# A change to a kernel

A Trainium2 kernel in Tile for eight cores. Each change is traced through the code before it is run; then its result is given, and at the end why.

## The inputs

From the reference program:

~~~python
kernel_name = 'mk_xattn_ffn_d1_seqx_r8_167d5c'
~~~

The reference program's inputs, by name, type and shape, before any split over the cores:

~~~text
x: bfloat16 [32, 128, 128]
ctx_1024: bfloat16 [32, 128, 128]
L0_xattn_Wq: bfloat16 [128, 128]
L0_xattn_bq: bfloat16 [128]
L0_xattn_Wk: bfloat16 [128, 128]
L0_xattn_bk: bfloat16 [128]
L0_xattn_Wv: bfloat16 [128, 128]
L0_xattn_bv: bfloat16 [128]
L0_xattn_Wo: bfloat16 [128, 128]
L0_xattn_bo: bfloat16 [128]
L0_ffn_w_g: bfloat16 [8, 128]
L0_ffn_c_fc: bfloat16 [8, 128, 512]
L0_ffn_c_proj: bfloat16 [8, 512, 128]
~~~

## The kernel

This version passes the check below.

~~~python
import concourse.bass as bass
import concourse.tile as tile
from concourse import mybir
from concourse.masks import make_identity, make_upper_triangular
F32 = mybir.dt.float32
I32 = mybir.dt.int32
BF = mybir.dt.bfloat16
H = mybir.dt.float16
ALU = mybir.AluOpType
ACTF = mybir.ActivationFunctionType
AX = mybir.AxisListType
ET = mybir.EngineType
NB = 4
E = 8
CAP = 1280.0
GROUPS = [list(range(8))]
RSQ8 = 8.0 ** -0.5
DEN_MAX = 1e30
NR = 5
ORDER = """
jk:3:3 st:0 jk:3:1 tc:0:0 jk:3:2 wkm tce:0:A pw:0 st:1 km:0:1 km:1:2 ap:0
pw:1 vm:0:3 kme:0:V tx:0:0 kme:1:A txe:0:V ve:0:A tc:1:1 ap:1 qm:0:2 xb jk:0:2
R qe:0:A tx:1:0 tce:1:V jk:3:2 txe:1:V sx:1:0:0 ones sx:0:0:1 upper km:3:3 km:2:2
qm:1:1 kme:3:V vm:1:0 pm0 perm sx:1:1:0 kme:2:V wgt:3 wge qe:1:V sx:0:1:1 ve:1:V
jk:3:3 ltri sx:3:1:0 av:1:2 jk:0:2 nr:1 sx:2:0:1 sel av:0:3 ct:1:1 jk:0:1 nr:0
sx:2:1:0 jk:2:2 cte:1 ct:0:0 wo:1:2 sx:3:0:1 cte:0 xe:1 wo:0:3 jk:1:2 xe:0 av:2:1
s2:0 jk:3:3 nr:2 av:3:0 pw2:0 jk:3:2 nr:3 ct:2:2 jk:3:3 x1h:0 a2:0 ct:3:3
jk:1:2 cte:3 t2:0:1 cte:2 wo:3:0 fl t2e:0:A wo:2:3 xe:2 lgm:0:2 ur:2:0 xe:3
s2:1 flm:1 ur:1:1 jk:0:4 rt:0 pw2:1 ur:3:0 sq:2:V x1h:1 jk:2:2 a2:1 ur:7:1
fle sq:1:V t2:1:3 jk:2:2 ur:6:0 t2e:1:V sq:3:V lgm:1:0 jk:2:2 rt:1 ur:8:1 jk:2:2
sq:7:V ur:12:0 IF:2 jk:2:3 sq:8:V lr:1 cm:3 dw:2:0 lre cme d1 dw:3
sq:12:V cc sq:6:P ex ur:4:1 d2 ur:11:0 dw:12:1 gr dw:8:3 sq:4:P ur:9:1
dw:6:2 sc:1 dw:7 sq:11:V ur:0:0 sq:9:V ur:14:1 dw:4:0 sc:3 dw:9 sq:0:V ai:1:2
ur:5:0 sc:4 ur:13:1 sq:14:V dw:0:3 dw:1 sq:5:V ac:4 ur:10:0 sc:0 dw:5 sq:13:V
ai:0:3 ac:0 sc:2 ac:1 dw:13 sq:10:V ur:15:1 sc:6 dw:10:0 ac:2 dw:11 ac:3
sq:15:V dw:14:1 em:0 sc:5 dw:15 ac:5 sc:7 ac:6 jk:3:2 ac:7 em:1
"""
def input_shard_spec():
    ax = ("core_a", "core_b", "hbm")
    return {"x": (ax, None, None), "ctx_1024": (ax, None, None)}
def kernel(tc, ins, outs):
    nc = tc.nc
    V, S, G, T = nc.vector, nc.scalar, nc.gpsimd, nc.tensor
    out = outs[0][:]
    ins = {k: v[:] for k, v in ins.items()}
    from contextlib import ExitStack
    with ExitStack() as es:
        es.enter_context(tc.manual_schedule(engines={ET.PE, ET.Activation, ET.DVE, ET.Pool}))
        cst = es.enter_context(tc.tile_pool(name="cst", bufs=1))
        wk = es.enter_context(tc.tile_pool(name="wk", bufs=2))
        ffp = es.enter_context(tc.tile_pool(name="ffp", bufs=3))
        ps = es.enter_context(tc.tile_pool(name="ps", bufs=1, space=bass.MemoryType.PSUM))
        def bank(k, dt=F32):
            return ps.tile([128, 512 if dt == F32 else 1024], dt, tag=f"b{k}", bufs=1, name=f"b{k}")
        def big(k):
            return ps.tile([128, 1024], F32, tag=f"big{k}", bufs=1, name=f"big{k}")
        def act_copy(o, i):
            S.activation(out=o, in_=i, func=ACTF.Copy)
        def dve_copy(o, i):
            V.tensor_copy(out=o, in_=i)
        copy = {"A": act_copy, "V": dve_copy}
        x = cst.tile([128, NB, 128], BF, name="x")
        ctx = cst.tile([128, NB, 128], BF, name="ctx")
        xr = ins["x"].rearrange("b p c -> p b c")
        cr = ins["ctx_1024"].rearrange("b p c -> p b c")
        wts, bia = {}, {}
        def ldw(n, eng):
            t = cst.tile([128, 128], BF, name="w" + n)
            eng.dma_start(out=t[:], in_=ins["L0_xattn_" + n])
            wts[n] = t
        def ldb(n, eng):
            t = cst.tile([128, 1], BF, name="b" + n)
            eng.dma_start(out=t[:], in_=ins["L0_xattn_" + n].rearrange("(p o) -> p o", o=1))
            bia[n] = t
        nc.sync.dma_start(out=x[:, 0:2, :], in_=xr[:, 0:2, :])
        nc.scalar.dma_start(out=ctx[:, 0:2, :], in_=cr[:, 0:2, :])
        ldw("Wk", nc.sync)
        ldw("Wq", nc.scalar)
        nc.sync.dma_start(out=x[:, 2:4, :], in_=xr[:, 2:4, :])
        nc.sync.dma_start(out=ctx[:, 2:4, :], in_=cr[:, 2:4, :])
        ldb("bq", nc.scalar)
        ldw("Wv", nc.sync)
        ldb("bv", nc.sync)
        ldw("Wo", nc.sync)
        bo = cst.tile([128, 128], BF, name="bo")
        nc.sync.dma_start(out=bo[:], in_=ins["L0_xattn_bo"].partition_broadcast(128))
        wg = cst.tile([8, 128], BF, name="wg")
        nc.sync.dma_start(out=wg[:], in_=ins["L0_ffn_w_g"])
        wfc = cst.tile([128, E, 512], BF, name="wfc")
        wpj = cst.tile([128, E, 4, 128], BF, name="wpj")
        for e0 in (0, 4):
            nc.sync.dma_start(out=wfc[:, e0:e0 + 4, :], in_=ins["L0_ffn_c_fc"][e0:e0 + 4].rearrange("e c f -> c e f"))
            nc.sync.dma_start(
                out=wpj[:, e0:e0 + 4, :, :],
                in_=ins["L0_ffn_c_proj"][e0:e0 + 4].rearrange("e (p j) c -> p e j c", j=4),
            )
        jkt = cst.tile([128, 512], BF, name="jkt")
        V.memset(jkt[:], 0.5)
        identb = cst.tile([128, 128], BF, name="identb")
        make_identity(nc, identb[:])
        mh = cst.tile([128, 2], F32, name="mh")
        G.memset(mh[:], -0.5)
        cmask = cst.tile([128, 4, 4, 4, 8], BF, name="cmask")
        V.memset(cmask[:], 0.0)
        for m in range(4):
            V.memset(cmask[:, m, :, m, :], 1.0)
        ident = cst.tile([128, 128], H, name="ident")
        V.tensor_copy(out=ident[:], in_=identb[:])
        vaug = cst.tile([128, NB, 16, 9], BF, name="vaug")
        G.memset(vaug[:], 1.0)
        def flat(ap):
            return ap.rearrange("p b t -> p (b t)")
        hs = [slice(0, 2), slice(2, 4)]
        def persistent(name, shape, dt):
            return cst.tile([128] + shape, dt, name=name)
        ctxT = persistent("ctxT", [NB, 128], BF)
        xn = persistent("xn", [NB, 128], H)
        xnT = persistent("xnT", [NB, 128], H)
        Km = persistent("Km", [NB, 4, 128], H)
        QT = persistent("QT", [NB, 128], H)
        Wkm = persistent("Wkm", [4, 128], BF)
        xb = persistent("xb", [NB, 128], F32)
        x1 = persistent("x1", [NB, 128], F32)
        x1h = persistent("x1h", [NB, 128], H)
        xn2 = persistent("xn2", [NB, 128], H)
        xn2T = persistent("xn2T", [NB, 128], H)
        lg = persistent("lg", [NB, E], F32)
        t8 = persistent("t8", [NB, E], F32)
        ria = persistent("ria", [NB, 16], F32)
        ones = persistent("ones", [128], H)
        ut = persistent("ut", [128], H)
        us = persistent("us", [128], H)
        sel = persistent("sel", [4, 128], H)
        R = persistent("R", [32], F32)
        wgT = persistent("wgT", [8], H)
        perm = persistent("perm", [2, 2, 128], H)
        ltc = persistent("ltc", [8, 8], F32)
        lt = persistent("lt", [8], F32)
        pm = persistent("pm", [16, 2, 8], F32)
        oh = persistent("oh", [NB, 2, E], H)
        w = persistent("w", [NB, E], F32)
        ohf = [oh[:, t].rearrange("p k e -> p (k e)") for t in range(NB)]
        ec = persistent("ec", [8, 16], F32)
        rk = persistent("rk", [NB, 16], F32)
        wo = persistent("wo", [NB, 2, E], F32)
        dd = persistent("dd", [NB], F32)
        ex = persistent("ex", [NB], F32)
        pp = persistent("pp", [NB, 2], F32)
        cnt = persistent("cnt", [16], F32)
        every = [persistent(f"every{h}", [8, 256], BF) for h in range(2)]
        outv = out.rearrange("b s c -> (b s) c").rearrange("(r h p i) c -> h p r (i c)", r=8, h=2, i=2)
        t_ = {}
        def ln_stats(src, key):
            mv = cst.tile([128, 2, 2], F32, name=key + "mv")
            sts = []
            for i in range(2):
                st = cst.tile([128, 6], F32, name=f"{key}st{i}")
                V.bn_stats(out=st[:], in_=src[:, i, :])
                sts.append(st)
            for i in range(2):
                V.bn_aggr(out=mv[:, i, :], in_=sts[i][:])
            rs = cst.tile([128, 2], F32, name=key + "rs")
            V.tensor_scalar_add(out=rs[:], in0=mv[:, :, 1], scalar1=1e-5)
            t_[key] = (mv, rs)
        def ln_pow(key):
            G.tensor_tensor(out=t_[key][1][:], in0=t_[key][1][:], in1=mh[:], op=ALU.pow)
        def ln_apply(src, dst, key):
            mv, rs = t_[key]
            for i in range(2):
                V.tensor_scalar(out=dst[:, i, :], in0=src[:, i, :], scalar1=mv[:, i, 0:1], scalar2=rs[:, i:i + 1],
                                op0=ALU.subtract, op1=ALU.mult)
        def transposes(key, k, src, dt):
            t_[key] = pt = bank(k, dt)
            for i in range(2):
                T.transpose(out=pt[:, i * 128:(i + 1) * 128], in_=src[:, i, :], identity=(identb if dt == BF else ident)[:])
        def wkm():
            V.tensor_tensor(out=Wkm[:], in0=wts["Wk"][:].unsqueeze(1).to_broadcast([128, 4, 128]),
                            in1=cmask[:].rearrange("p m j n d -> p m (j n d)"), op=ALU.mult)
        def km(b, k):
            t_[f"km{b}"] = pk = bank(k)
            for m in range(4):
                T.matmul(out=pk[:, m * 128:(m + 1) * 128], lhsT=Wkm[:, m, :], rhs=ctxT[:, b, :], start=True, stop=True)
        def qm(h, k):
            t_[f"qm{h}"] = pq = bank(k)
            T.matmul(out=pq[:, 0:256], lhsT=wts["Wq"][:], rhs=flat(xnT[:, hs[h], :]), start=True, stop=True)
        def qe(h, e):
            pq = t_[f"qm{h}"]
            if e == "A":
                S.activation(out=flat(QT[:, hs[h], :]), in_=pq[:, 0:256], func=ACTF.Identity, bias=bia["bq"][:])
            else:
                V.tensor_scalar(out=flat(QT[:, hs[h], :]), in0=pq[:, 0:256], scalar1=bia["bq"][:], scalar2=None, op0=ALU.add)
        def vm(h, k):
            t_[f"vm{h}"] = pv = bank(k)
            for i in range(2):
                T.matmul(out=pv[:, i * 128:(i + 1) * 128], lhsT=ctxT[:, 2 * h + i, :], rhs=wts["Wv"][:], start=True, stop=True)
        def ve(h, e):
            copy[e](vaug[:, hs[h], :, 0:8], t_[f"vm{h}"][:, 0:256].rearrange("p (b h d) -> p b h d", b=2, h=16))
        def sx(b, jp, k):
            if f"E{b}" not in t_:
                t_[f"E{b}"] = wk.tile([128, 16, 128], BF, name="Et", bufs=3)
            s = big(k)
            for m in range(4):
                for j in (2 * jp, 2 * jp + 1):
                    r = slice(32 * j, 32 * j + 32)
                    T.matmul(out=s[:, (j % 2) * 512 + m * 128:(j % 2) * 512 + m * 128 + 128], lhsT=Km[r, b, m, :],
                             rhs=QT[r, b, :], start=True, stop=True)
            S.activation(out=t_[f"E{b}"][:, 8 * jp:8 * jp + 8, :], in_=s[:].rearrange("p (h q) -> p h q", h=8),
                         func=ACTF.Exp, scale=RSQ8)
        def heads(a):
            return a[:, 0:144].rearrange("p (h d) -> p h d", h=16)
        def av(b, k):
            t_[f"av{b}"] = a = bank(k)
            for h in range(16):
                T.matmul(out=heads(a)[:, h, :], lhsT=t_[f"E{b}"][:, h, :], rhs=vaug[:, b, h, :], start=True, stop=True)
        def normalise(a, ri, cn):
            V.reciprocal(out=ri, in_=heads(a)[:, :, 8])
            V.tensor_tensor(out=cn.rearrange("p (h d) -> p h d", h=16), in0=heads(a)[:, :, 0:8],
                            in1=ri.unsqueeze(2).to_broadcast([128, 16, 8]), op=ALU.mult)
        def nr(b):
            t_[f"cn{b}"] = cn = wk.tile([128, 128], H, name="cn")
            normalise(t_[f"av{b}"], ria[:, b, :], cn[:])
        def ct(b, k):
            t_[f"ct{b}"] = p = bank(k, H)
            T.transpose(out=p[:, 0:128], in_=t_[f"cn{b}"][:], identity=ident[:])
        def cte(b):
            t_[f"cT{b}"] = cT = wk.tile([128, 128], H, name="cT")
            V.tensor_scalar(out=cT[:], in0=t_[f"ct{b}"][:, 0:128], scalar1=bia["bv"][:], scalar2=None, op0=ALU.add)
        def wom(b, k):
            t_[f"wo{b}"] = po = bank(k)
            T.matmul(out=po[:, 0:128], lhsT=t_[f"cT{b}"][:], rhs=wts["Wo"][:], start=True, stop=True)
        def xe(b):
            V.tensor_tensor(out=x1[:, b, :], in0=t_[f"wo{b}"][:, 0:128], in1=xb[:, b, :], op=ALU.add)
        def lgm(h, k):
            t_[f"lg{h}"] = pl = bank(k)
            tv = flat(xn2T[:, hs[h], :]).rearrange("p (t i) -> p i t", i=2)
            for i in range(2):
                T.matmul(out=pl[:, i * 8:i * 8 + 8], lhsT=tv[:, i, :], rhs=wgT[:], start=True, stop=True)
        def rt(h):
            bs = hs[h]
            V.tensor_copy(out=lg[:, bs, :].rearrange("p b e -> p (b e)"), in_=t_[f"lg{h}"][:, 0:16])
            for i in range(2):
                V.max(out=t8[:, 2 * h + i, :], in_=lg[:, 2 * h + i, :])
            V.tensor_tensor(out=oh[:, bs, 0, :], in0=lg[:, bs, :], in1=t8[:, bs, 0:1].to_broadcast([128, 2, E]), op=ALU.is_equal)
            ge = wk.tile([128, 2, E], H, name="ge")
            V.tensor_tensor(out=ge[:], in0=lg[:, bs, :], in1=t8[:, bs, 1:2].to_broadcast([128, 2, E]), op=ALU.is_ge)
            V.tensor_tensor(out=oh[:, bs, 1, :], in0=ge[:], in1=oh[:, bs, 0, :], op=ALU.subtract)
        def fl():
            dn = wk.tile([128, NB, 16], F32, name="dn")
            V.reciprocal(out=dn[:], in_=ria[:])
            V.tensor_tensor(out=dn[:], in0=dn[:], in1=ria[:], op=ALU.max)
            mx = wk.tile([128, 1], F32, name="mx")
            V.tensor_reduce(out=mx[:], in_=dn[:], axis=AX.XY, op=ALU.max)
            t_["fl"] = f = wk.tile([128, 1], H, name="fl")
            V.tensor_scalar(out=f[:], in0=mx[:], scalar1=DEN_MAX, scalar2=None, op0=ALU.is_gt)
        def flm(k):
            t_["flp"] = pf = bank(k)
            T.matmul(out=pf[:, 0:1], lhsT=ones[:], rhs=t_["fl"][:], start=True, stop=True)
        def fle():
            t_["fi"] = fi = wk.tile([128, 1], I32, name="fi")
            V.tensor_copy(out=fi[:], in_=t_["flp"][:, 0:1])
        def cm(k):
            t_["cm"] = pc = bank(k)
            for t in range(NB):
                T.matmul(out=pc[:, 0:16], lhsT=ones[:], rhs=ohf[t], start=(t == 0), stop=(t == NB - 1))
        def cme():
            V.tensor_copy(out=cnt[:], in_=t_["cm"][:, 0:16])
        def cc():
            with tc.collective(replica_groups=GROUPS, shared_outs=[ec[:]], sems=1) as c:
                (recv,) = c.sems
                inc = c.remote_dma_broadcast_einops(ec[:], cnt[:], remote_sem=recv, repeat="R p f -> S p R f")
                c.wait_inc(recv, inc, acquire=[ec[:]])
        def lr(k):
            t_["lr"] = pr = bank(k)
            for hb in range(2):
                for i in range(2):
                    o = pr[:, (2 * hb + i) * 16:(2 * hb + i) * 16 + 16]
                    mats = [(ones, t) for t in range(2 * hb)] + [(ut, 2 * hb), (ut if i else us, 2 * hb + 1)]
                    for n, (l, t) in enumerate(mats):
                        T.matmul(out=o, lhsT=l[:], rhs=ohf[t], start=(n == 0), stop=(n == len(mats) - 1))
        def lre():
            V.tensor_copy(out=rk[:].rearrange("p b k -> p (b k)"), in_=t_["lr"][:, 0:64])
        def d1():
            V.tensor_tensor(out=dd[:], in0=t8[:, :, 1], in1=t8[:, :, 0], op=ALU.subtract)
        def exq():
            S.activation(out=ex[:], in_=dd[:], func=ACTF.Exp)
        def d2():
            V.tensor_scalar(out=dd[:], in0=ex[:], scalar1=1.0, scalar2=None, op0=ALU.add)
            V.reciprocal(out=pp[:, :, 0], in_=dd[:])
            V.tensor_tensor(out=pp[:, :, 1], in0=ex[:], in1=pp[:, :, 0], op=ALU.mult)
            V.tensor_tensor(out=wo[:], in0=oh[:], in1=pp[:].unsqueeze(3).to_broadcast([128, NB, 2, E]), op=ALU.mult)
        def gr():
            V.tensor_tensor(out=pm[:, :, 0, :], in0=ec[:].rearrange("p r k -> p k r"),
                            in1=lt[:].unsqueeze(1).to_broadcast([128, 16, 8]), op=ALU.mult)
            V.tensor_copy(out=pm[:, 8:16, 1, :], in_=ec[:, :, 0:8].rearrange("p r k -> p k r"))
            off = wk.tile([128, 16], F32, name="off")
            V.tensor_reduce(out=off[:], in_=pm[:], axis=AX.XY, op=ALU.add)
            V.tensor_tensor(out=rk[:], in0=rk[:], in1=off[:].unsqueeze(1).to_broadcast([128, NB, 16]), op=ALU.add)
            V.scalar_tensor_tensor(out=rk[:], in0=rk[:], scalar=CAP, in1=wo[:].rearrange("p b k e -> p b (k e)"),
                                   op0=ALU.is_le, op1=ALU.mult)
            V.tensor_tensor(out=w[:], in0=rk[:, :, 0:8], in1=rk[:, :, 8:16], op=ALU.add)
        A, rs_, yds, scs, accs = {}, {}, {}, {}, {}
        ups, sqs = [], []
        def ur(u, k):
            hb, e = divmod(u, 8)
            h = big(k)
            for j in range(4):
                T.matmul(out=h[:, j * 256:(j + 1) * 256], lhsT=wfc[:, e, j::4], rhs=flat(xn2T[:, hs[hb], :]),
                         start=True, stop=True)
            rs_[u] = r = ffp.tile([128, 1024], BF, name=f"r{u % NR}", bufs=1)
            ups.append(u)
            S.activation(out=r[:], in_=h[:], func=ACTF.Relu)
        def sq(u, e):
            A[u] = a = cst.tile([128, 4, 256], BF, name=f"A{u}")
            sqs.append(u)
            {"V": V, "P": G}[e].tensor_tensor(out=a[:].rearrange("p j t -> p (j t)"), in0=rs_[u][:], in1=rs_[u][:], op=ALU.mult)
        def dw(u, k=None):
            hb, e = divmod(u, 8)
            if u % 2 == 0:
                yds[u // 2] = bank(k)
            yd = yds[u // 2]
            for i in range(2):
                c0 = ((e % 2) * 2 + i) * 128
                for j in range(4):
                    T.matmul(out=yd[:, c0:c0 + 128], lhsT=A[u][:, j, i::2], rhs=wpj[:, e, j, :], start=(j == 0), stop=(j == 3))
        def sc(p):
            hb, q = divmod(p, 4)
            scs[p] = s = ffp.tile([128, 2, 2, 128], BF, name="sc")
            V.tensor_tensor(out=s[:], in0=yds[p][:].rearrange("p (e b c) -> p e b c", e=2, b=2),
                            in1=w[:, hs[hb], 2 * q:2 * q + 2].rearrange("p b e -> p e b").unsqueeze(3).to_broadcast([128, 2, 2, 128]),
                            op=ALU.mult)
        def ai(hb, k):
            accs[hb] = acc = bank(k)
            for i in range(2):
                for bb in range(2):
                    T.matmul(out=acc[:, i * 128:(i + 1) * 128], lhsT=perm[:, i, bb, :], rhs=x1h[:, 2 * hb + bb, :],
                             start=(i == 0 and bb == 0), stop=False, skip_group_check=True)
        def ac(p):
            for z in range(2):
                T.matmul(out=accs[p // 4][:, 0:256], lhsT=identb[:], rhs=scs[p][:, z].rearrange("p b c -> p (b c)"),
                         start=False, stop=(p % 4 == 3 and z == 1), skip_group_check=True)
        def em(hb):
            mine = cst.tile([128, 256], BF, name=f"mine{hb}")
            S.activation(out=mine[:], in_=accs[hb][:, 0:256], func=ACTF.Copy)
            with tc.collective(replica_groups=GROUPS, shared_outs=[every[hb][:]], sems=1) as c:
                (recv,) = c.sems
                inc = c.remote_dma_broadcast_einops(every[hb][:], mine[:], remote_sem=recv, repeat="R p f -> S p R f")
                c.wait_inc(recv, inc, acquire=[every[hb][:]])
            nc.sync.dma_start(out=outv[hb], in_=every[hb][:])
        def slow(k):
            Et = wk.tile([128, 16, 128], BF, name="EtS", bufs=1)
            NM = wk.tile([128, 4, 32], H, name="NM", bufs=1)
            mT = wk.tile([128, 128], H, name="mT", bufs=1)
            ri = wk.tile([128, 16], F32, name="riS", bufs=1)
            cn = wk.tile([128, 128], H, name="cnS", bufs=1)
            cT = wk.tile([128, 128], H, name="cTS", bufs=1)
            Qs = wk.tile([128, 128], H, name="Qs", bufs=1)
            Ks = wk.tile([128, 4, 128], H, name="Ks", bufs=1)
            Vs = wk.tile([128, 16, 9], BF, name="Vs", bufs=1)
            with tc.For_i(0, NB, 1) as b:
                one = bass.ds(b, 1)
                V.tensor_copy(out=Qs[:], in_=QT[:, one, :].rearrange("p o q -> p (o q)"))
                V.tensor_copy(out=Ks[:].rearrange("p m k -> p (m k)"), in_=Km[:, one, :, :].rearrange("p o m k -> p (o m k)"))
                V.tensor_copy(out=Vs[:].rearrange("p h d -> p (h d)"), in_=vaug[:, one, :, :].rearrange("p o h d -> p (o h d)"))
                V.memset(NM[:], 0.0)
                for j in range(4):
                    s = bank(k)
                    r = slice(32 * j, 32 * j + 32)
                    T.matmul(out=s[:], lhsT=Qs[r, :], rhs=Ks[r, :, :].rearrange("p m k -> p (m k)"), start=True, stop=True)
                    V.tensor_reduce(out=NM[:, j, 0:4], in_=s[:].rearrange("p (m k) -> p m k", m=4), axis=AX.X, op=ALU.max,
                                    negate=True)
                mt = bank(k, H)
                T.transpose(out=mt[:, 0:128], in_=NM[:].rearrange("p j m -> p (j m)"), identity=ident[:])
                V.tensor_copy(out=mT[:], in_=mt[:, 0:128])
                for j in range(4):
                    s = bank(k)
                    r = slice(32 * j, 32 * j + 32)
                    for m in range(4):
                        o = s[:, m * 128:m * 128 + 128]
                        T.matmul(out=o, lhsT=Ks[r, m, :], rhs=Qs[r, :], start=True, stop=False)
                        T.matmul(out=o, lhsT=sel[r, m, :], rhs=mT[r, :], start=False, stop=True)
                    S.activation(out=Et[:, 4 * j:4 * j + 4, :], in_=s[:].rearrange("p (h q) -> p h q", h=4), func=ACTF.Exp,
                                 scale=RSQ8)
                a = bank(k)
                for h in range(16):
                    T.matmul(out=heads(a)[:, h, :], lhsT=Et[:, h, :], rhs=Vs[:, h, :], start=True, stop=True)
                normalise(a, ri[:], cn[:])
                c = bank(k, H)
                T.transpose(out=c[:, 0:128], in_=cn[:], identity=ident[:])
                V.tensor_scalar(out=cT[:], in0=c[:, 0:128], scalar1=bia["bv"][:], scalar2=None, op0=ALU.add)
                po = bank(k)
                T.matmul(out=po[:, 0:128], lhsT=cT[:], rhs=wts["Wo"][:], start=True, stop=True)
                V.tensor_tensor(out=x1[:, one, :].rearrange("p o c -> p (o c)"), in0=po[:, 0:128], in1=xb[:, one, :].rearrange("p o c -> p (o c)"), op=ALU.add)
            for h in range(2):
                ln_stats(x1[:, hs[h], :], f"S{h}")
                ln_pow(f"S{h}")
                V.tensor_copy(out=x1h[:, hs[h], :], in_=x1[:, hs[h], :])
                ln_apply(x1[:, hs[h], :], xn2[:, hs[h], :], f"S{h}")
                transposes("St", k, xn2[:, hs[h], :], H)
                V.tensor_copy(out=flat(xn2T[:, hs[h], :]), in_=t_["St"][:, 0:256])
                lgm(h, k)
                rt(h)
            rS = wk.tile([128, 1024], BF, name="rS", bufs=1)
            for u in ups:
                hb, e = divmod(u, 8)
                r = rS if u in sqs else rs_[u]
                for j2 in range(2):
                    h = bank(k)
                    for j in range(2):
                        T.matmul(out=h[:, j * 256:(j + 1) * 256], lhsT=wfc[:, e, 2 * j2 + j::4], rhs=flat(xn2T[:, hs[hb], :]),
                                 start=True, stop=True)
                    S.activation(out=r[:, j2 * 512:(j2 + 1) * 512], in_=h[:], func=ACTF.Relu)
                if u in sqs:
                    V.tensor_tensor(out=A[u][:].rearrange("p j t -> p (j t)"), in0=r[:], in1=r[:], op=ALU.mult)
        def fallback(k):
            val = nc.values_load(t_["fi"][0:1, 0:1], engines=(ET.PE, ET.DVE, ET.Activation, ET.Pool, ET.SP), min_val=0, max_val=128,
                                 skip_runtime_bounds_check_because="a count of at most 128 partitions, only compared")
            with tc.If(val > 0):
                slow(k)
        def t2e(h, e):
            copy[e](flat(xn2T[:, hs[h], :]), t_[f"t2{h}"][:, 0:256])
        def upper():
            make_upper_triangular(nc, ut[:], val=1.0, diag=True)
            make_upper_triangular(nc, us[:], val=1.0, diag=False)
        def permc():
            G.memset(perm[:], 0.0)
            for i in range(2):
                for bb in range(2):
                    G.affine_select(out=perm[:, i, bb, :], in_=perm[:, i, bb, :], pattern=[[-2, 128]],
                                    compare_op=ALU.not_equal, fill=1.0, base=128 * bb - i, channel_multiplier=1)
        def ltri():
            G.memset(ltc[:], 1.0)
            G.affine_select(out=ltc[:], in_=ltc[:], pattern=[[1, 8], [-1, 8]], compare_op=ALU.is_gt, fill=0.0, base=0,
                            channel_multiplier=0)
            pid = nc.gpsimd.partition_id()
            G.tensor_copy(out=lt[:], in_=ltc[:, bass.ds(pid, 1), :].rearrange("p o r -> p (o r)"))
        def wgt(k):
            t_["wgt"] = p = bank(k, BF)
            T.transpose(out=p[:, 0:8], in_=wg[:], identity=identb[0:8, 0:8])
        def keep_warm(k, n):
            p = bank(k)
            for _ in range(n):
                T.matmul(out=p[:, 0:256], lhsT=jkt[:, 0:128], rhs=jkt[:, 0:256], start=True, stop=True)
        tasks = {
            "jk": keep_warm,
            "st": lambda h: ln_stats(x[:, hs[h], :], f"L{h}"),
            "pw": lambda h: ln_pow(f"L{h}"),
            "ap": lambda h: ln_apply(x[:, hs[h], :], xn[:, hs[h], :], f"L{h}"),
            "tc": lambda h, k: transposes(f"tc{h}", k, ctx[:, hs[h], :], BF),
            "tce": lambda h, e: copy[e](flat(ctxT[:, hs[h], :]), t_[f"tc{h}"][:, 0:256]),
            "wkm": wkm, "km": km,
            "kme": lambda b, e: copy[e](Km[:, b].rearrange("p m k -> p (m k)"), t_[f"km{b}"][:]),
            "tx": lambda h, k: transposes(f"tx{h}", k, xn[:, hs[h], :], H),
            "txe": lambda h, e: copy[e](flat(xnT[:, hs[h], :]), t_[f"tx{h}"][:, 0:256]),
            "qm": qm, "qe": qe, "vm": vm, "ve": ve, "sx": sx, "av": av, "nr": nr, "ct": ct, "cte": cte, "wo": wom, "xe": xe,
            "s2": lambda h: ln_stats(x1[:, hs[h], :], f"M{h}"),
            "pw2": lambda h: ln_pow(f"M{h}"),
            "x1h": lambda h: G.tensor_copy(out=x1h[:, hs[h], :], in_=x1[:, hs[h], :]),
            "a2": lambda h: ln_apply(x1[:, hs[h], :], xn2[:, hs[h], :], f"M{h}"),
            "t2": lambda h, k: transposes(f"t2{h}", k, xn2[:, hs[h], :], H),
            "t2e": t2e, "lgm": lgm, "rt": rt, "fl": fl, "flm": flm, "fle": fle, "IF": fallback,
            "cm": cm, "cme": cme, "cc": cc, "lr": lr, "lre": lre, "d1": d1, "ex": exq, "d2": d2, "gr": gr,
            "ur": ur, "sq": sq, "dw": dw, "sc": sc, "ai": ai, "ac": ac, "em": em,
            "xb": lambda: G.tensor_tensor(out=xb[:], in0=x[:], in1=bo[:].unsqueeze(1).to_broadcast([128, NB, 128]), op=ALU.add),
            "ones": lambda: G.memset(ones[:], 1.0),
            "upper": upper, "perm": permc, "ltri": ltri,
            "R": lambda: V.tensor_reduce(out=R[:], in_=identb[:].rearrange("p (j m) -> p m j", j=4), axis=AX.X, op=ALU.add),
            "sel": lambda: G.tensor_copy(out=sel[:], in_=R[:, 0:4].unsqueeze(2).to_broadcast([128, 4, 128])),
            "pm0": lambda: G.memset(pm[:], 0.0),
            "wgt": wgt,
            "wge": lambda: V.tensor_copy(out=wgT[:], in_=t_["wgt"][:, 0:8]),
        }
        for item in ORDER.split():
            name, *args = item.split(":")
            tasks[name](*[int(a) if a.isdigit() else a for a in args])
~~~

## The check

Each version is built for the chip and then run in the instruction-level simulator with its race detector on. The run must end, and the outputs must be finite and agree with the reference within bounds. A version can fail by a data race, a semaphore race, a deadlock, NaN or inf, wrong values, a read of memory that it has not written, or a refusal by the build. The simulator fills memory that was never written with NaN and refuses most reads of bytes that still belong to an earlier tile. Tile gives a tile its slot at its first write; tiles of one tag take their slots in the order in which the code first writes them, while other ready work may be reordered; a deadlock over slots is found when the kernel is built.

## Change 1, to the kernel above

~~~diff
--- before.py
+++ after.py
@@ -18,22 +18,22 @@
 DEN_MAX = 1e30
 NR = 5
 ORDER = """
-jk:3:3 st:0 jk:3:1 tc:0:0 jk:3:2 wkm tce:0:A pw:0 st:1 km:0:1 km:1:2 ap:0
-pw:1 vm:0:3 kme:0:V tx:0:0 kme:1:A txe:0:V ve:0:A tc:1:1 ap:1 qm:0:2 xb jk:0:2
-R qe:0:A tx:1:0 tce:1:V jk:3:2 txe:1:V sx:1:0:0 ones sx:0:0:1 upper km:3:3 km:2:2
-qm:1:1 kme:3:V vm:1:0 pm0 perm sx:1:1:0 kme:2:V wgt:3 wge qe:1:V sx:0:1:1 ve:1:V
-jk:3:3 ltri sx:3:1:0 av:1:2 jk:0:2 nr:1 sx:2:0:1 sel av:0:3 ct:1:1 jk:0:1 nr:0
-sx:2:1:0 jk:2:2 cte:1 ct:0:0 wo:1:2 sx:3:0:1 cte:0 xe:1 wo:0:3 jk:1:2 xe:0 av:2:1
-s2:0 jk:3:3 nr:2 av:3:0 pw2:0 jk:3:2 nr:3 ct:2:2 jk:3:3 x1h:0 a2:0 ct:3:3
-jk:1:2 cte:3 t2:0:1 cte:2 wo:3:0 fl t2e:0:A wo:2:3 xe:2 lgm:0:2 ur:2:0 xe:3
-s2:1 flm:1 ur:1:1 jk:0:4 rt:0 pw2:1 ur:3:0 sq:2:V x1h:1 jk:2:2 a2:1 ur:7:1
-fle sq:1:V t2:1:3 jk:2:2 ur:6:0 t2e:1:V sq:3:V lgm:1:0 jk:2:2 rt:1 ur:8:1 jk:2:2
-sq:7:V ur:12:0 IF:2 jk:2:3 sq:8:V lr:1 cm:3 dw:2:0 lre cme d1 dw:3
-sq:12:V cc sq:6:P ex ur:4:1 d2 ur:11:0 dw:12:1 gr dw:8:3 sq:4:P ur:9:1
-dw:6:2 sc:1 dw:7 sq:11:V ur:0:0 sq:9:V ur:14:1 dw:4:0 sc:3 dw:9 sq:0:V ai:1:2
-ur:5:0 sc:4 ur:13:1 sq:14:V dw:0:3 dw:1 sq:5:V ac:4 ur:10:0 sc:0 dw:5 sq:13:V
-ai:0:3 ac:0 sc:2 ac:1 dw:13 sq:10:V ur:15:1 sc:6 dw:10:0 ac:2 dw:11 ac:3
-sq:15:V dw:14:1 em:0 sc:5 dw:15 ac:5 sc:7 ac:6 jk:3:2 ac:7 em:1
+jk:3:1 jk:3:3 jk:3:2 st:0 jk:3:1 tc:0:0 wkm jk:3:3 pw:0 tce:0:A st:1 jk:3:1
+km:0:1 vm:0:2 ap:0 km:1:3 kme:0:A pw:1 ve:0:V tx:0:0 kme:1:A tc:1:1 txe:0:V ap:1
+tce:1:A qm:0:2 xb jk:3:2 km:2:0 R qe:0:A vm:1:3 wgt:1 kme:2:V sx:0:0:0 ones
+sx:1:0:1 upper ve:1:V km:3:2 tx:1:0 wge txe:1:V pm0 kme:3:V ltri sx:0:1:0 qm:1:3
+jk:0:3 qe:1:V sx:1:1:1 jk:2:5 sel sx:2:0:0 av:0:1 jk:3:2 nr:0 sx:3:1:1 av:1:0 ct:0:2
+jk:1:1 nr:1 sx:3:0:0 jk:1:2 cte:0 ct:1:3 jk:1:1 sx:2:1:1 cte:1 wo:0:1 jk:3:3 xe:0
+av:3:0 s2:0 jk:3:3 x1h:0 av:2:2 jk:1:1 nr:2 t2:0:3 pw2:0 jk:1:1 t2e:0:V ct:2:1
+nr:3 ur:4:0 cte:2 fl lgm:0:2 ct:3:3 ur:3:1 rt:0 flm:0 jk:1:1 ur:2:0 fle
+cte:3 sq:4:V wo:1:1 ur:1:1 xe:1 s2:1 x1h:1 ur:0:0 sq:2:V t2:1:2 pw2:1 ur:7:1
+t2e:1:V sq:1:V lgm:1:0 ur:6:0 rt:1 ur:9:1 sq:0:V IF:3 jk:3:1 cm:1 dw:2:2 cme
+d1 lr:0 cc dw:0:1 lre ex dw:1 sq:3:P d2 ai:0:0 ur:8:0 gr
+ur:5:1 dw:4:3 sq:6:P dw:3 ur:11:0 sc:0 sc:1 ac:0 ur:14:1 sq:9:V sq:8:P dw:6:1
+sq:11:V ac:1 ur:13:0 sq:5:V ur:10:1 sq:14:V sq:7:P dw:5 dw:8:2 sc:2 ur:12:0 sq:13:V
+ac:2 dw:9 sq:10:V ai:1:3 dw:7 sc:4 sq:12:P ur:15:1 sc:3 dw:10:2 ac:4 ac:3
+dw:11 em:0 sq:15:V dw:12:1 sc:5 dw:13 dw:14:0 sc:6 dw:15 ac:5 ac:6 sc:7
+ac:7 em:1
 """
 def input_shard_spec():
     ax = ("core_a", "core_b", "hbm")
@@ -61,7 +61,7 @@
         copy = {"A": act_copy, "V": dve_copy}
         x = cst.tile([128, NB, 128], BF, name="x")
         ctx = cst.tile([128, NB, 128], BF, name="ctx")
-        xr = ins["x"].rearrange("b p c -> p b c")
+        xr = ins["x"].rearrange("b s c -> (b s) c").rearrange("(h p i) c -> p h i c", h=2, i=2)
         cr = ins["ctx_1024"].rearrange("b p c -> p b c")
         wts, bia = {}, {}
         def ldw(n, eng):
@@ -72,11 +72,11 @@
             t = cst.tile([128, 1], BF, name="b" + n)
             eng.dma_start(out=t[:], in_=ins["L0_xattn_" + n].rearrange("(p o) -> p o", o=1))
             bia[n] = t
-        nc.sync.dma_start(out=x[:, 0:2, :], in_=xr[:, 0:2, :])
+        nc.sync.dma_start(out=x[:, 0:2, :], in_=xr[:, 0, :, :])
         nc.scalar.dma_start(out=ctx[:, 0:2, :], in_=cr[:, 0:2, :])
         ldw("Wk", nc.sync)
         ldw("Wq", nc.scalar)
-        nc.sync.dma_start(out=x[:, 2:4, :], in_=xr[:, 2:4, :])
+        nc.sync.dma_start(out=x[:, 2:4, :], in_=xr[:, 1, :, :])
         nc.sync.dma_start(out=ctx[:, 2:4, :], in_=cr[:, 2:4, :])
         ldb("bq", nc.scalar)
         ldw("Wv", nc.sync)
@@ -126,6 +126,8 @@
         xn2T = persistent("xn2T", [NB, 128], H)
         lg = persistent("lg", [NB, E], F32)
         t8 = persistent("t8", [NB, E], F32)
+        cT = persistent("cT", [2, 2, 2, 64], H)
+        rs2 = persistent("rs2", [NB], F32)
         ria = persistent("ria", [NB, 16], F32)
         ones = persistent("ones", [128], H)
         ut = persistent("ut", [128], H)
@@ -133,7 +135,6 @@
         sel = persistent("sel", [4, 128], H)
         R = persistent("R", [32], F32)
         wgT = persistent("wgT", [8], H)
-        perm = persistent("perm", [2, 2, 128], H)
         ltc = persistent("ltc", [8, 8], F32)
         lt = persistent("lt", [8], F32)
         pm = persistent("pm", [16, 2, 8], F32)
@@ -164,6 +165,19 @@
             t_[key] = (mv, rs)
         def ln_pow(key):
             G.tensor_tensor(out=t_[key][1][:], in0=t_[key][1][:], in1=mh[:], op=ALU.pow)
+        def ln2_centre(h):
+            mv = cst.tile([128, 2, 2], F32, name=f"M{h}mv")
+            for i in range(2):
+                st = wk.tile([128, 6], F32, name=f"M{i}st")
+                V.bn_stats(out=st[:], in_=x1[:, 2 * h + i, :])
+                V.bn_aggr(out=mv[:, i, :], in_=st[:])
+            for i in range(2):
+                V.tensor_scalar(out=xn2[:, 2 * h + i, :], in0=x1[:, 2 * h + i, :], scalar1=mv[:, i, 0:1], scalar2=None,
+                                op0=ALU.subtract)
+            t_[f"M{h}"] = mv
+        def ln2_pow(h):
+            G.tensor_scalar(out=rs2[:, hs[h]], in0=t_[f"M{h}"][:, :, 1], scalar1=1e-5, scalar2=None, op0=ALU.add)
+            G.tensor_tensor(out=rs2[:, hs[h]], in0=rs2[:, hs[h]], in1=mh[:], op=ALU.pow)
         def ln_apply(src, dst, key):
             mv, rs = t_[key]
             for i in range(2):
@@ -184,11 +198,12 @@
             t_[f"qm{h}"] = pq = bank(k)
             T.matmul(out=pq[:, 0:256], lhsT=wts["Wq"][:], rhs=flat(xnT[:, hs[h], :]), start=True, stop=True)
         def qe(h, e):
-            pq = t_[f"qm{h}"]
+            o = QT[:, hs[h], :].rearrange("p b (i q) -> p i b q", i=2)
+            i = t_[f"qm{h}"][:, 0:256].rearrange("p (i b q) -> p i b q", i=2, b=2)
             if e == "A":
-                S.activation(out=flat(QT[:, hs[h], :]), in_=pq[:, 0:256], func=ACTF.Identity, bias=bia["bq"][:])
+                S.activation(out=o, in_=i, func=ACTF.Identity, bias=bia["bq"][:])
             else:
-                V.tensor_scalar(out=flat(QT[:, hs[h], :]), in0=pq[:, 0:256], scalar1=bia["bq"][:], scalar2=None, op0=ALU.add)
+                V.tensor_scalar(out=o, in0=i, scalar1=bia["bq"][:], scalar2=None, op0=ALU.add)
         def vm(h, k):
             t_[f"vm{h}"] = pv = bank(k)
             for i in range(2):
@@ -223,18 +238,19 @@
             t_[f"ct{b}"] = p = bank(k, H)
             T.transpose(out=p[:, 0:128], in_=t_[f"cn{b}"][:], identity=ident[:])
         def cte(b):
-            t_[f"cT{b}"] = cT = wk.tile([128, 128], H, name="cT")
-            V.tensor_scalar(out=cT[:], in0=t_[f"ct{b}"][:, 0:128], scalar1=bia["bv"][:], scalar2=None, op0=ALU.add)
-        def wom(b, k):
-            t_[f"wo{b}"] = po = bank(k)
-            T.matmul(out=po[:, 0:128], lhsT=t_[f"cT{b}"][:], rhs=wts["Wo"][:], start=True, stop=True)
-        def xe(b):
-            V.tensor_tensor(out=x1[:, b, :], in0=t_[f"wo{b}"][:, 0:128], in1=xb[:, b, :], op=ALU.add)
+            V.tensor_scalar(out=cT[:, b // 2, :, b % 2, :], in0=t_[f"ct{b}"][:, 0:128].rearrange("p (i q) -> p i q", i=2),
+                            scalar1=bia["bv"][:], scalar2=None, op0=ALU.add)
+        def wom(h, k):
+            t_[f"wo{h}"] = po = bank(k)
+            for i in range(2):
+                T.matmul(out=po[:, i * 128:(i + 1) * 128], lhsT=cT[:, h, i].rearrange("p b q -> p (b q)"), rhs=wts["Wo"][:],
+                         start=True, stop=True)
+        def xe(h):
+            V.tensor_tensor(out=flat(x1[:, hs[h], :]), in0=t_[f"wo{h}"][:, 0:256], in1=flat(xb[:, hs[h], :]), op=ALU.add)
         def lgm(h, k):
             t_[f"lg{h}"] = pl = bank(k)
-            tv = flat(xn2T[:, hs[h], :]).rearrange("p (t i) -> p i t", i=2)
-            for i in range(2):
-                T.matmul(out=pl[:, i * 8:i * 8 + 8], lhsT=tv[:, i, :], rhs=wgT[:], start=True, stop=True)
+            for i in range(2):
+                T.matmul(out=pl[:, i * 8:i * 8 + 8], lhsT=xn2T[:, 2 * h + i, :], rhs=wgT[:], start=True, stop=True)
         def rt(h):
             bs = hs[h]
             V.tensor_copy(out=lg[:, bs, :].rearrange("p b e -> p (b e)"), in_=t_[f"lg{h}"][:, 0:16])
@@ -281,11 +297,14 @@
             V.tensor_copy(out=rk[:].rearrange("p b k -> p (b k)"), in_=t_["lr"][:, 0:64])
         def d1():
             V.tensor_tensor(out=dd[:], in0=t8[:, :, 1], in1=t8[:, :, 0], op=ALU.subtract)
+            V.tensor_tensor(out=dd[:], in0=dd[:], in1=rs2[:], op=ALU.mult)
         def exq():
             S.activation(out=ex[:], in_=dd[:], func=ACTF.Exp)
         def d2():
             V.tensor_scalar(out=dd[:], in0=ex[:], scalar1=1.0, scalar2=None, op0=ALU.add)
-            V.reciprocal(out=pp[:, :, 0], in_=dd[:])
+            V.tensor_tensor(out=rs2[:], in0=rs2[:], in1=rs2[:], op=ALU.mult)
+            V.reciprocal(out=dd[:], in_=dd[:])
+            V.tensor_tensor(out=pp[:, :, 0], in0=dd[:], in1=rs2[:], op=ALU.mult)
             V.tensor_tensor(out=pp[:, :, 1], in0=ex[:], in1=pp[:, :, 0], op=ALU.mult)
             V.tensor_tensor(out=wo[:], in0=oh[:], in1=pp[:].unsqueeze(3).to_broadcast([128, NB, 2, E]), op=ALU.mult)
         def gr():
@@ -321,19 +340,16 @@
             for i in range(2):
                 c0 = ((e % 2) * 2 + i) * 128
                 for j in range(4):
-                    T.matmul(out=yd[:, c0:c0 + 128], lhsT=A[u][:, j, i::2], rhs=wpj[:, e, j, :], start=(j == 0), stop=(j == 3))
+                    T.matmul(out=yd[:, c0:c0 + 128], lhsT=A[u][:, j, i * 128:(i + 1) * 128], rhs=wpj[:, e, j, :], start=(j == 0), stop=(j == 3))
         def sc(p):
             hb, q = divmod(p, 4)
-            scs[p] = s = ffp.tile([128, 2, 2, 128], BF, name="sc")
+            scs[p] = s = ffp.tile([128, 2, 2, 128], BF, name="sc", bufs=8)
             V.tensor_tensor(out=s[:], in0=yds[p][:].rearrange("p (e b c) -> p e b c", e=2, b=2),
                             in1=w[:, hs[hb], 2 * q:2 * q + 2].rearrange("p b e -> p e b").unsqueeze(3).to_broadcast([128, 2, 2, 128]),
                             op=ALU.mult)
         def ai(hb, k):
             accs[hb] = acc = bank(k)
-            for i in range(2):
-                for bb in range(2):
-                    T.matmul(out=acc[:, i * 128:(i + 1) * 128], lhsT=perm[:, i, bb, :], rhs=x1h[:, 2 * hb + bb, :],
-                             start=(i == 0 and bb == 0), stop=False, skip_group_check=True)
+            T.matmul(out=acc[:, 0:256], lhsT=ident[:], rhs=flat(x1h[:, hs[hb], :]), start=True, stop=False, skip_group_check=True)
         def ac(p):
             for z in range(2):
                 T.matmul(out=accs[p // 4][:, 0:256], lhsT=identb[:], rhs=scs[p][:, z].rearrange("p b c -> p (b c)"),
@@ -352,7 +368,7 @@
             mT = wk.tile([128, 128], H, name="mT", bufs=1)
             ri = wk.tile([128, 16], F32, name="riS", bufs=1)
             cn = wk.tile([128, 128], H, name="cnS", bufs=1)
-            cT = wk.tile([128, 128], H, name="cTS", bufs=1)
+            cTs = wk.tile([128, NB, 128], H, name="cTs", bufs=1)
             Qs = wk.tile([128, 128], H, name="Qs", bufs=1)
             Ks = wk.tile([128, 4, 128], H, name="Ks", bufs=1)
             Vs = wk.tile([128, 16, 9], BF, name="Vs", bufs=1)
@@ -386,15 +402,15 @@
                 normalise(a, ri[:], cn[:])
                 c = bank(k, H)
                 T.transpose(out=c[:, 0:128], in_=cn[:], identity=ident[:])
-                V.tensor_scalar(out=cT[:], in0=c[:, 0:128], scalar1=bia["bv"][:], scalar2=None, op0=ALU.add)
-                po = bank(k)
-                T.matmul(out=po[:, 0:128], lhsT=cT[:], rhs=wts["Wo"][:], start=True, stop=True)
-                V.tensor_tensor(out=x1[:, one, :].rearrange("p o c -> p (o c)"), in0=po[:, 0:128], in1=xb[:, one, :].rearrange("p o c -> p (o c)"), op=ALU.add)
+                V.tensor_scalar(out=cTs[:, one, :].rearrange("p o q -> p (o q)"), in0=c[:, 0:128], scalar1=bia["bv"][:],
+                                scalar2=None, op0=ALU.add)
             for h in range(2):
-                ln_stats(x1[:, hs[h], :], f"S{h}")
-                ln_pow(f"S{h}")
+                V.tensor_copy(out=cT[:, h], in_=cTs[:, hs[h], :].rearrange("p b (i q) -> p i b q", i=2))
+                wom(h, k)
+                xe(h)
+                ln2_centre(h)
+                ln2_pow(h)
                 V.tensor_copy(out=x1h[:, hs[h], :], in_=x1[:, hs[h], :])
-                ln_apply(x1[:, hs[h], :], xn2[:, hs[h], :], f"S{h}")
                 transposes("St", k, xn2[:, hs[h], :], H)
                 V.tensor_copy(out=flat(xn2T[:, hs[h], :]), in_=t_["St"][:, 0:256])
                 lgm(h, k)
@@ -421,12 +437,6 @@
         def upper():
             make_upper_triangular(nc, ut[:], val=1.0, diag=True)
             make_upper_triangular(nc, us[:], val=1.0, diag=False)
-        def permc():
-            G.memset(perm[:], 0.0)
-            for i in range(2):
-                for bb in range(2):
-                    G.affine_select(out=perm[:, i, bb, :], in_=perm[:, i, bb, :], pattern=[[-2, 128]],
-                                    compare_op=ALU.not_equal, fill=1.0, base=128 * bb - i, channel_multiplier=1)
         def ltri():
             G.memset(ltc[:], 1.0)
             G.affine_select(out=ltc[:], in_=ltc[:], pattern=[[1, 8], [-1, 8]], compare_op=ALU.is_gt, fill=0.0, base=0,
@@ -452,17 +462,15 @@
             "tx": lambda h, k: transposes(f"tx{h}", k, xn[:, hs[h], :], H),
             "txe": lambda h, e: copy[e](flat(xnT[:, hs[h], :]), t_[f"tx{h}"][:, 0:256]),
             "qm": qm, "qe": qe, "vm": vm, "ve": ve, "sx": sx, "av": av, "nr": nr, "ct": ct, "cte": cte, "wo": wom, "xe": xe,
-            "s2": lambda h: ln_stats(x1[:, hs[h], :], f"M{h}"),
-            "pw2": lambda h: ln_pow(f"M{h}"),
+            "s2": ln2_centre, "pw2": ln2_pow,
             "x1h": lambda h: G.tensor_copy(out=x1h[:, hs[h], :], in_=x1[:, hs[h], :]),
-            "a2": lambda h: ln_apply(x1[:, hs[h], :], xn2[:, hs[h], :], f"M{h}"),
             "t2": lambda h, k: transposes(f"t2{h}", k, xn2[:, hs[h], :], H),
             "t2e": t2e, "lgm": lgm, "rt": rt, "fl": fl, "flm": flm, "fle": fle, "IF": fallback,
             "cm": cm, "cme": cme, "cc": cc, "lr": lr, "lre": lre, "d1": d1, "ex": exq, "d2": d2, "gr": gr,
             "ur": ur, "sq": sq, "dw": dw, "sc": sc, "ai": ai, "ac": ac, "em": em,
             "xb": lambda: G.tensor_tensor(out=xb[:], in0=x[:], in1=bo[:].unsqueeze(1).to_broadcast([128, NB, 128]), op=ALU.add),
             "ones": lambda: G.memset(ones[:], 1.0),
-            "upper": upper, "perm": permc, "ltri": ltri,
+            "upper": upper, "ltri": ltri,
             "R": lambda: V.tensor_reduce(out=R[:], in_=identb[:].rearrange("p (j m) -> p m j", j=4), axis=AX.X, op=ALU.add),
             "sel": lambda: G.tensor_copy(out=sel[:], in_=R[:, 0:4].unsqueeze(2).to_broadcast([128, 4, 128])),
             "pm0": lambda: G.memset(pm[:], 0.0),
~~~

### Trace

1. The diff, hunk by hunk.
- `ORDER` is rewritten: new banks and task order, `perm` and `a2` gone, `wo` and `xe` indexed by half.
- `xr` becomes "(h p i) c -> p h i c", and the two `x` loads take `xr[:, h, :, :]`.
- Persistent `cT` [2,2,2,64] fp16 and `rs2` [4] fp32 are added; `perm` and `permc` go.
- `ln2_centre` writes `xn2` centred only, with `st` from `wk` tags `M0st`, `M1st`; `ln2_pow` writes `rs2` on GpSimd.
- `qe`, `cte`, `wom`, `xe`, `lgm` get new views.
- `d1` and `d2` fold in `rs2`.
- `dw` slices `A` contiguously, `sc` gets `bufs=8`, `ai` becomes one identity matmul.
- `slow` uses `cTs` and the new helpers.

2. Token layout. Rows are `h*256 + 2p + i`, so `x[p, 2h+i]` is token 256h+2p+i, the layout of `outv` "(r h p i)". After `tx`, column i*128+p of `pq` holds that token. With p = 64b+q, the token is 256h+128b+2q+i, in batch 2h+b. `qe` reads "p (i b q)" and writes `QT[:, 2h+b, i*64+q]`, so batch 2h+b meets `Km[r, 2h+b]`. For h=1, i=1, p=70: token 397, batch 3, b=1, q=6, consistent. `cte(b)` writes `cT[:, b//2, i, b%2, q]`; `wom` reads `cT[:, h, i]` as (b q) = p, a contiguous 128 columns, giving output partition p, block i, which matches `xb[:, 2h+i]`. `lgm`, `dw` (`i * 128:(i + 1) * 128`) and `ai` all use block 2h+i, partition p. `lr` counted in (h, p, i) order before through `tv[:, i, :]` and receives the same order now.

3. Scale algebra. Logits lack the factor r = `rs2` > 0, so top-2 choice is unchanged. `d1` multiplies the gap by r. relu(r·y)² = r²·relu(y)², and `d2` puts r² into `pp[:, :, 0]`, which `pp[:, :, 1] = ex * pp[:, :, 0]` inherits. `d1` precedes `d2` in `ORDER`, so `rs2` is squared after its read. Writers `pw2:0`, `pw2:1` come before `IF:3` and `d1`. `xn2` in fp16 holds x1 − mean, finite for ordinary activations. `ln2_pow` reads SBUF only, legal on GpSimd; `add` and `pow` there are ordered by tile dependencies.

4. Writers before readers. `tce:0` precedes `km:0/1`, `vm:0`; `tce:1` precedes `km:2`, `vm:1`, `km:3`. `sx:0:0` follows `kme:0`, `qe:0`; `sx:2:0` follows `kme:2`, `qe:1`; `sx:3:1` follows `kme:3`. `wo:0` follows `cte:0`, `cte:1`; `wo:1` follows `cte:2`, `cte:3`. `s2:0` follows `xe:0`, `t2:0` follows `s2:0`. `fl` follows nr 0, 1, 2, 3. `R` precedes `sel`, `pm0` and `ltri` precede `gr`, `wge` precedes `lgm`.

5. Bank 0, each tile read before the next is written: tc0(tce0), tx0(txe0), km2(kme2), tx1(txe1), jk, av1(nr1), av3(nr3), flm(fle), lg1(rt1), lr(lre), acc0 from `ai:0:0` through ac 0, 1, 2, 3 and `em:0`, then `dw:14:0`. `av:3:0` comes after `nr:1`, `flm:0` after `nr:3`. No early takeover.

6. Bank 1: jk, km0(kme0), `tc:1:1` after `kme:0`, (tce1), wgt(wge), av0(nr0), jk ×3, wo0(xe0), jk ×2, ct2(cte2), `jk:1:1` after `cte:2`, wo1(xe1), cm(cme), `dw:0:1` with `dw:1` then sc0, `dw:6:1` after `sc:0`, `dw:7`, sc3, `dw:12:1`, `dw:13`, sc6. Clean.

7. Bank 2: km... none early: vm0(ve0), qm0(qe0), km3(kme3), `jk:2:5`, ct0(cte0), av2(nr2), lg0(rt0), t21(t2e1), `dw:2:2`, `dw:3`, sc1, `dw:8:2`, `dw:9`, sc4, `dw:10:2` after `sc:4`, `dw:11`, sc5. Bank 3: jk, km1(kme1), `jk:3:2`, vm1(ve1), qm1(qe1), jk, ct1(cte1), jk ×2, t20(t2e0), ct3(cte3), IF, jk, `dw:4:3`, `dw:5`, sc2, `ai:1:3` after `sc:2`, ac 4, 5, 6, 7, `em:1`. Both clean.

8. `Et` has 3 slots. First writes: E0 (`sx:0:0`), E1, E2 (`sx:2:0`), E3 (`sx:3:1`). E3 needs a freed slot; `av:0:1` precedes it on PE and needs E0's two halves, already issued. `cn` has 2 slots: `nr:2` follows `ct:0`, `nr:3` follows `ct:1`. `M{i}st` is written and read at once.

9. Does a `r{u % 5}` slot get reclaimed before its `sq`? One slot per tag.
- r4: u4, `sq:4`, u9, `sq:9`, u14.
- r3: u3 early; `sq:3:P` comes after `IF`, before `ur:8:0`; `sq:8:P` before `ur:13:0`.
- r2: u2, `sq:2`, `ur:7:1`; `sq:7:P` before `ur:12:0`.
- r1: u1, `sq:1`, `ur:6:0`; `sq:6:P` before `ur:11:0`.
- r0: u0, `sq:0`, `ur:5:1`; `sq:5:V`, `ur:10:1`; `sq:10:V`, `ur:15:1`.
`ur:7` follows `sq:2`, `ur:9` follows `sq:4`, `ur:6` follows `sq:1`. Every reclaim waits on an earlier-listed task, so no cycle forms.

10. `ur` for half 1: `ur:9:1` follows `t2e:1:V`. All 16 of `ur` and `sq` appear. Each `dw` after its `sq`: dw2, dw0, dw1 (sq 2, 0, 1 before IF), dw4, dw3 (`sq:3:P`), dw6, dw5 (`sq:5:V` just before), dw8, dw9, dw7, dw10, dw11, dw12, dw13, dw14, dw15. Each even `dw` precedes its odd partner, so `yds` exists. Each `ac` follows its `sc`: 0, 1, 2, 4, 3, 5, 6, 7. `sc:0` follows `gr`.

11. Accumulation. `ai` starts with `start=True` over columns 0:256, all partitions. The Trainium skill, PSUM — Partial Sum Buffer, states that such a matmul clears the bank's bits and sets those it writes, so the later `ac` matmuls add. No other matmul enters bank 0 or 3 while the sums are open (steps 5, 7). `stop` lands on `ac:3` and `ac:7`, last in each group. `ident` and `x1h` are both fp16.

12. `slow` at `IF:3`. `ups` = 4,3,2,1,0,7,6,9; `sqs` = 4,2,1,0. The unsquared u3, u7, u6, u9 own r3, r2, r1, r4 at that point, so `rs_[u]` is live. Bank 3 is free after `cte:3`. `wom(h, k)` and `xe(h)` run back to back. `ln2_centre` reallocates `M{h}mv` in the one-slot pool; the earlier tile's last reader is `pw2:h`, listed before IF, and nothing after IF reads `t_["M{h}"]`, since results pass through persistent `rs2`. Whether Tile accepts a tag reused across the `If` edge is not shown for this tag; `ge` in `rt` and bank tiles have the same shape of use, and release precedes the block here.

13. Operand legality. `qe` uses partition plus three free dims on both engines, PSUM fp32 read, fp16 SBUF write. `cte` writes runs of 64 with stride 128. Space: `sc` grows by 5 KiB per partition, `cTs` and `cT` by about 2 KiB, `perm` frees 1 KiB; the total is near 70 KiB, far under the limit. The cross-core steps keep their order `cc`, `em:0`, `em:1` with unchanged bodies.

14. Weighing. No bank, slot or layout fault follows from the printed lines. The riskiest new access is `wom` reading `cT[:, h, i]` after two strided `cte` writes per half, closed by `cte:0 … cte:1 wo:0:1` and `cte:3 … wo:1:1`. Remaining risks are a build objection to the reused `M{h}mv` tag and rounding shifts in routing from unscaled fp16 `xn2`. The forecast is a pass.

Verdict before the run: it passes the check (chance of passing: 77 in 100).

### Result

The version passed the check.

## Why change 1 passed

A near version deadlocked:

~~~text
concourse.bass_interp.DeadlockException: Deadlock detected!
Tile sc_1135 (needed by I-1136, InstTensorTensor from kernel.py::347) is waiting for a slot of tag 'sc' (without tag= or offset=, a tile's tag is its name) of pool 'ffp' (bufs=3); all of that tag's slots are held by sc_1029, sc_1040, sc_1123.
Tile b2_1156 (needed by I-1157, InstMatmult from kernel.py::352) is waiting for a slot of tag 'b2' (without tag= or offset=, a tile's tag is its name) of pool 'ps' (bufs=1); all of that tag's slots are held by b2_1063.
If the tiles on a line above must be live at the same time, raise bufs= for their tag or give some of them another tag.
[cut]
~~~

From that version to this one:

~~~diff
--- before.py
+++ after.py
@@ -20,19 +20,19 @@
 ORDER = """
 jk:3:1 jk:3:3 jk:3:2 st:0 jk:3:1 tc:0:0 wkm jk:3:3 pw:0 tce:0:A st:1 jk:3:1
-km:1:1 vm:0:2 ap:0 km:0:3 kme:1:A pw:1 ve:0:A tx:0:0 tc:1:1 kme:0:A txe:0:V tce:1:V
-qm:0:2 xb ap:1 km:2:0 qe:0:A km:3:3 R vm:1:1 kme:2:V sx:1:0:0 ones sx:1:1:1
-upper kme:3:V tx:1:2 wgt:0 ve:1:V pm0 jk:3:4 txe:1:V wge ltri sx:0:1:0 qm:1:3
-jk:0:3 qe:1:V sx:0:0:1 av:1:1 sel jk:3:3 nr:1 sx:3:1:0 jk:3:2 ct:1:2 jk:3:2 sx:2:1:1
-cte:1 av:0:0 jk:2:1 nr:0 sx:3:0:0 jk:2:2 ct:0:3 jk:2:1 sx:2:0:1 cte:0 wo:0:1 jk:3:3
-xe:0 av:3:2 s2:0 jk:3:3 x1h:0 av:2:0 jk:1:1 nr:3 t2:0:3 pw2:0 jk:1:1 t2e:0:V
-ct:3:1 nr:2 lgm:0:2 ur:3:0 cte:3 fl ct:2:3 ur:0:1 cte:2 flm:0 rt:0 wo:1:1
-ur:1:0 xe:1 fle s2:1 x1h:1 ur:4:1 sq:0:V ur:5:0 pw2:1 t2:1:3 sq:3:V ur:2:1
-t2e:1:V sq:4:V lgm:1:2 ur:8:0 rt:1 ur:9:1 sq:2:V IF:1 jk:1:1 lr:0 d1 cm:3
-dw:4:2 lre cme dw:0:0 cc ex ur:7:0 sq:8:V sq:5:P ur:13:1 d2 dw:8:3
-dw:2:1 gr sq:1:P ur:6:0 dw:3 ur:10:1 sq:13:V dw:5 sc:1 sq:6:P ur:11:0 sc:2
-dw:1 sq:10:V ai:0:1 ur:15:1 sc:0 dw:10:2 sq:7:P sq:11:V ur:12:0 sq:9:V dw:6:0 sq:15:V
-ur:14:1 dw:9 sq:12:V ac:0 dw:11 sc:4 dw:7 sq:14:P sc:5 dw:12:3 sc:3 dw:13
-ai:1:2 ac:4 sc:6 ac:5 dw:14:0 dw:15 ac:6 ac:1 sc:7 ac:2 ac:3 ac:7
-em:0 em:1
+km:0:1 vm:0:2 ap:0 km:1:3 kme:0:A pw:1 ve:0:V tx:0:0 kme:1:A tc:1:1 txe:0:V ap:1
+tce:1:A qm:0:2 xb jk:3:2 km:2:0 R qe:0:A vm:1:3 wgt:1 kme:2:V sx:0:0:0 ones
+sx:1:0:1 upper ve:1:V km:3:2 tx:1:0 wge txe:1:V pm0 kme:3:V ltri sx:0:1:0 qm:1:3
+jk:0:3 qe:1:V sx:1:1:1 jk:2:5 sel sx:2:0:0 av:0:1 jk:3:2 nr:0 sx:3:1:1 av:1:0 ct:0:2
+jk:1:1 nr:1 sx:3:0:0 jk:1:2 cte:0 ct:1:3 jk:1:1 sx:2:1:1 cte:1 wo:0:1 jk:3:3 xe:0
+av:3:0 s2:0 jk:3:3 x1h:0 av:2:2 jk:1:1 nr:2 t2:0:3 pw2:0 jk:1:1 t2e:0:V ct:2:1
+nr:3 ur:4:0 cte:2 fl lgm:0:2 ct:3:3 ur:3:1 rt:0 flm:0 jk:1:1 ur:2:0 fle
+cte:3 sq:4:V wo:1:1 ur:1:1 xe:1 s2:1 x1h:1 ur:0:0 sq:2:V t2:1:2 pw2:1 ur:7:1
+t2e:1:V sq:1:V lgm:1:0 ur:6:0 rt:1 ur:9:1 sq:0:V IF:3 jk:3:1 cm:1 dw:2:2 cme
+d1 lr:0 cc dw:0:1 lre ex dw:1 sq:3:P d2 ai:0:0 ur:8:0 gr
+ur:5:1 dw:4:3 sq:6:P dw:3 ur:11:0 sc:0 sc:1 ac:0 ur:14:1 sq:9:V sq:8:P dw:6:1
+sq:11:V ac:1 ur:13:0 sq:5:V ur:10:1 sq:14:V sq:7:P dw:5 dw:8:2 sc:2 ur:12:0 sq:13:V
+ac:2 dw:9 sq:10:V ai:1:3 dw:7 sc:4 sq:12:P ur:15:1 sc:3 dw:10:2 ac:4 ac:3
+dw:11 em:0 sq:15:V dw:12:1 sc:5 dw:13 dw:14:0 sc:6 dw:15 ac:5 ac:6 sc:7
+ac:7 em:1
 """
 def input_shard_spec():
@@ -344,5 +344,5 @@
         def sc(p):
             hb, q = divmod(p, 4)
-            scs[p] = s = ffp.tile([128, 2, 2, 128], BF, name="sc")
+            scs[p] = s = ffp.tile([128, 2, 2, 128], BF, name="sc", bufs=8)
             V.tensor_tensor(out=s[:], in0=yds[p][:].rearrange("p (e b c) -> p e b c", e=2, b=2),
                             in1=w[:, hs[hb], 2 * q:2 * q + 2].rearrange("p b e -> p e b").unsqueeze(3).to_broadcast([128, 2, 2, 128]),
~~~

The weak point is the slot count of tag `sc`. The rule comes from the code and the message: under `tc.manual_schedule` each listed engine (PE, Activation, DVE, Pool) follows `ORDER`, and a slot frees only after its tile's last use, for `sc` the read by the PE task `ac`.

The near version had `bufs=3`. It wrote `sc:1`, `sc:2`, `sc:0`, freed one by `ac:0`, then wrote `sc:4`. `sc_1135` (I-1136), which is `sc:5` when tiles and instructions are counted along that `ORDER` (the count lands on 1029, 1040, 1063, 1123, 1135 and 1156), found all three slots held by `sc:1`, `sc:2`, `sc:4`. Their readers `ac:4`, `ac:1`, `ac:2` stood on PE behind `ai:1:2`. That task, I-1157 by the same count, needed `b2`, held by the `dw:10:2` tile that only `sc:5` releases. The cycle is found at build, so no program reaches a chip.

This version closes it twice. `name="sc", bufs=8` gives eight tiles eight slots. The new `ORDER` keeps at most two unread (`sc:0 sc:1 ac:0`, `sc:4` with `sc:3`, `sc:5` with `sc:6`), so three slots would likely suffice (not run), and `ai:1:3` takes bank 3 after `sc:2`. The original kernel managed with three because its `ORDER` never had more than three unread: `ac:4` preceded `sc:0`, its fourth `sc` write, `ac:0` preceded `sc:2`, and `ac:1` preceded `sc:6`. The simulator pass settles nothing about the chip.

The trace in hindsight. The forecast was right. Steps 5 to 7 decided the bank side; `sc` slots were never counted.

Step 6, "Bank 1: jk, km0": the opening `jk:3:1` uses bank 3; `km:0:1` is first.
Step 9, "u9, `sq:9`, u14" and "earlier-listed task": `ORDER` has `ur:14:1 sq:9:V`. It holds because the Relu on ScalarE waits while `sq:9` on VectorE needs nothing from u14.
Step 10, "`sq:5:V` just before": three tasks lie between.
Step 13, "near 70 KiB": `wfc` 8, `wpj` 8, `A` 32, `r` 10, `Et` 12, `EtS` 4, `every` 8, `sc` 8 already give 90.

Step 12 guessed on `M{h}mv` inside `If`; the build accepted it. Routing stayed within bounds.

To carry over. When a manually scheduled task order is rewritten, count per tag the tiles written but not yet read against `bufs`. For each write that must wait, check that the freeing reader does not stand on its engine behind a task that needs a bank this write releases.
